# A change to a kernel

A Trainium2 kernel in raw Bass. Each change is traced through the code before it is run; then its result is given, and at the end why.

## The inputs

From the reference program:

~~~python
kernel_name = 'mk_seq_postln_d1_jaxref_r8_9aef4d'
~~~

The reference program's inputs, by name, type and shape:

~~~text
L0_attn_x: float32 [2, 2048, 128]
L0_attn_Wq: float32 [128, 512]
L0_attn_Wk: float32 [128, 512]
L0_attn_Wv: float32 [128, 128]
L0_attn_Wb: float32 [128, 4]
L0_attn_Wg: float32 [128, 128]
L0_attn_Wo: float32 [128, 128]
L0_attn_norm_w: float32 [32]
L0_ffn_gate_w: float32 [8, 128]
L0_ffn_w1: float32 [8, 128, 448]
L0_ffn_w2: float32 [8, 448, 128]
L0_ffn_w3: float32 [8, 128, 448]
~~~

## The kernel

This version passes the check below. Parts that the changes do not touch are left out, as marked.

~~~python
from contextlib import ExitStack
import numpy as np
import concourse.bass as bass
from concourse import mybir
F32 = mybir.dt.float32
F32R = mybir.dt.float32r
BF16 = mybir.dt.bfloat16
I32 = mybir.dt.int32
U32 = mybir.dt.uint32
ALU = mybir.AluOpType
ACT = mybir.ActivationFunctionType
AX = mybir.AxisListType
P = 128
B, S, D = 2, 2048, 128
H, DK, DV = 4, 128, 32
E, F, TOPK = 8, 448, 2
CAP = int(S * TOPK / E * 1.25)
FC, FT = F // P, F % P
HID = 2 * FC + 1
NT = B * S // P
NP = NT // B
U = B * H
ROWS = B * E * CAP
SPARE = 4 * P
CT = CAP // P
HALF = CAP // 2
W = D + 2
EPS = 1e-5
LG = 4
XF, XR = 5, 5
SCALE = DK ** -0.5
BLK = 16 * 32 + 16
VW = H * DV + H
XW = D + E
# ... lines 35 to 41 stand in the diff
YR, AR, VR = 4, 4, 4
def order_of_fills():
    return [(kind, p - back, part) for p in range(NP + LAST) for kind, back, part in STEP_FILLS if 0 <= p - back < NP]
FILLS = order_of_fills()
PLACE = {f: i for i, f in enumerate(FILLS)}
def bank(kind, n, part=0):
    return PLACE[kind, n, part] % 3
def group_of(n):
    return n if n < 2 else n // 2 + 1
def chunks_in(q):
    return (q,) if q < 2 else (2 * q - 2, 2 * q - 1)
def rows_in(q):
    return slice(64 * q, 64 * q + 64) if q < 2 else slice(0, P)
def at_group(what, n):
    if 0 <= n < NP and n == chunks_in(group_of(n))[-1]:
        what(group_of(n))
def at(what, n, *rest):
    if 0 <= n < NP:
        what(n, *rest)
def wait(eng, sem, value):
    if isinstance(value, int) and value <= 0:
        return
    eng.wait_ge(sem, value)
def apart(eng):
    eng.nop(nofuse=True)
class Link:
    def __init__(self, eng, sem):
        self.eng, self.sem, self.n, self.off = eng, sem, 0, 0
    def mark(self, ins):
        ins.then_inc(self.sem, 1)
        self.n += 1
        return self.n + self.off
    def until(self, value):
        self.eng.wait_ge(self.sem, value)
    def __call__(self, ins):
        self.until(self.mark(ins))
# ... lines 78 to 98 left out
def flipped(k):
    return (XB, slice(0, YT * P), slice(0, YT * P)) if k == 0 else (REST, slice(256, 512), slice(YT * P, CAP))
def build(nc, x, xT, WkT, WqT, Wvb, Wg, Wo, norm_w, gateT, w13_in, w2, out):
    xs_d = nc.dram_tensor("slots_in", (ROWS + SPARE, W), F32, kind="Internal").ap()
    x1_d = nc.dram_tensor("x1_store", (NT * P + 2 * CAP, D), F32, kind="Internal").ap()
    ad_d = nc.dram_tensor("a_diag", (U * 4, 2 * BLK), F32, kind="Internal").ap()
    xi_d = nc.dram_tensor("inv16", (2, 2, U * P, 16), F32, kind="Internal").ap()
    bd_d = nc.dram_tensor("den_store", (2, P, U), F32, kind="Internal").ap()
# ... lines 107 to 109 left out
    with ctx:
        def sb(name, shape, dt=F32):
            return ctx.enter_context(nc.sbuf_tensor(name, shape, dt))
        def sem(name):
            return ctx.enter_context(nc.semaphore(name))
        ps = ctx.enter_context(nc.psum_tensor("ps", [P, 8, 512], F32))
# ... lines 116 to 139 left out
        Nq = sb("Nq", [P, H, D])
        wvb = sb("wvb", [P, VW])
        wg = sb("wg", [P, H * DV])
        wo0 = sb("wo0", [P, D])
        wox = sb("wox", [P, XW])
        woT = sb("woT", [P, P])
        rx = sb("rx", [P, XW])
        nw = sb("nw", [P, 1])
        gt = sb("gt", [P, E])
        xTs = sb("xTs", [P, B, S])
        xk = sb("xk", [P, B, NP, D])
        y = sb("y", [P, YR, B, H, P])
        gq = sb("gq", [P, 2, B, H, P])
        PT = sb("PT", [P, 2, U, P])
        V = sb("V", [P, VR, B, H * DV])
        G = sb("G", [P, 2 * P])
        Vk = sb("Vk", [P, 2, U, DV])
        silu = sb("silu", [P, 2, 2 * P])
        ssd = sb("ssd", [P, 3, U])
        lns = sb("lns", [P, U])
        sq = sb("sq", [P, 2, U])
        eb = sb("eb", [P, 2, B, H])
        eg = sb("eg", [P, 2 * P])
        lsg = sb("lsg", [P, 2 * P])
        sg = sb("sg", [P, 2 * P])
        ab = sb("ab", [P, 256])
        denb = sb("denb", [P, 16])
        denp = sb("denp", [P, 16])
        cden = sb("cden", [P, 16])
        c2b = sb("c2b", [P, 16])
        a16 = sb("a16", [P, 16, 16])
        xs = sb("xs", [P, 2, 16, 16])
        prod = sb("prod", [P, 240])
        xi = sb("xi", [P, 2, 2 * U, 32])
        xh = sb("xh", [P, 2, U, 16])
# ... lines 175 to 181 stand in the diff
        Zs = sb("Zs", [P, B, H * DV])
        KSt = sb("KSt", [P, B, P])
        R = sb("R", [P, U, DV])
        dT = sb("dT", [P, B, P])
        dl = sb("dl", [P, U, DV])
        o = sb("o", [P, 2 * P])
        osq = sb("osq", [P, 2 * P])
        osl = sb("osl", [P, 2 * P])
        oln = sb("oln", [P, 2 * P])
        orms = sb("orms", [P, 2 * P])
        og = sb("og", [P, 2 * P])
        bst = sb("bst", [P, 2, 6])
        mv = sb("mv", [P, 2, 2])
        ve = sb("ve", [P, 2])
        vl = sb("vl", [P, 2])
        rstd = sb("rstd", [P, 2])
        x1 = sb("x1", [P, 2, B, TOPK, W])
        lg = sb("lg", [P, 2, E])
        v8 = sb("v8", [P, 2, 8])
        i8 = sb("i8", [P, 2, 8], U32)
        nm = sb("nm", [P, 2])
        e8 = sb("e8", [P, 2, 8])
        es = sb("es", [P, 2])
        idxf = sb("idxf", [P, 2, TOPK])
        oh = sb("oh", [P, 2, TOPK, E])
        M = sb("M", [P, 2, B, E], BF16)
        pr = sb("pr", [P, 2, TOPK, E])
        cnt = sb("cnt", [P, 4])
        sc = sb("sc", [P, 4])
        sl = sb("sl", [P, 4])
        sv = sb("sv", [P, 4])
        rs = sb("rs", [P, 2])
        wv = sb("wv", [P, 2, TOPK])
        slot = sb("slot", [P, 2, 4], U32)
        w13 = sb("w13", [P, 2, 2, F])
# ... lines 217 to 230 left out
        A = hb[:].rearrange("p a c t -> p (a c t)")[:, 0:AR * U * P].rearrange("p (r u t) -> p r u t", r=AR, u=U)
# ... lines 232 to 255 left out
        setup_dve = sem("setup_dve")
# ... lines 257 to 291 left out
        z64_out = sem("z64_out")
# ... lines 293 to 297 left out
        z128_out = sem("z128_out")
# ... lines 299 to 311 left out
        o_out = sem("o_out")
        sum_mm = sem("sum_mm")
        orms_out = sem("orms_out")
# ... lines 315 to 331 left out
        link_act = sem("link_act")
# ... lines 333 to 358 left out
        def tiles_of(g):
            return slice(LG * g, LG * g + LG)
# ... lines 361 to 369 left out
        def cols(n):
            return slice(n * P, n * P + P)
        @block.sync
        def _(sp):
# ... lines 374 to 386 left out
            def load_xk(k):
                some = slice(k * NP // XK_CHUNKS, (k + 1) * NP // XK_CHUNKS)
# ... lines 389 to 391 left out
            diagonal = ad_d.rearrange("b (r x) -> (b r) x", x=33)[:, 0:1].rearrange("(u p) o -> p u o", u=U)
# ... lines 393 to 408 left out
            def send_blocks(n):
# ... lines 410 to 415 left out
                for k in range(4):
                    sp.dma_start(ad_d[k::4, 0:1024].rearrange("u (r c) -> r u c", c=32),
                                 A[32 * k:32 * k + 32, n % AR, :, 32 * k:32 * k + 32]).then_inc(a_st, 16)
            def load_blocks(n):
                half = slice(64 * (n % 2), 64 * (n % 2) + 64)
# ... lines 421 to 467 left out
            for n in range(4):
# ... lines 469 to 472 left out
                else:
                    for k, tiles in enumerate((slice(0, YT), slice(YT, CT))):
# ... lines 475 to 505 left out
        def _(pe):
            mm = nc.tensor.matmul
# ... lines 508 to 516 left out
            def setup_keys():
                pe.wait_ge(wk_ld, 16)
                for h in range(H):
                    last = mm(ps[:, LV, D * h:D * h + D], wkT[:, h, :], wkT[:, h, :], start=True, stop=True)
                last.then_inc(setup_mm, 1)
            def setup_rest():
                pe.wait_ge(w_ld, 16 * (4 + H))
                for h in range(H):
                    last = mm(ps[:, ZA, D * h:D * h + D], wqT[:, h, :], wkT[:, h, :], start=True, stop=True)
                last.then_inc(setup_mm, 1)
                pe.wait_ge(consts_dve, 1)
                mm(ps[:, MB, 0:E], avg[:], gt[:], start=True, stop=True).then_inc(setup_mm, 1)
                pe.wait_ge(setup_dve, 1)
                pe.wait_ge(consts_pool, 2)
                nc.tensor.transpose(ps[:, OB, 0:P], wox[:, 0:D], ident[:]).then_inc(setup_mm, 1)
                pe.wait_ge(setup_dve, 3)
                mm(ps[:, OB, 256:256 + E], woT[:], rx[:, D:XW], start=True, stop=True).then_inc(setup_mm, 1)
            def products(to, whole, parts, n):
                if n < XF:
                    return mm(to, whole, xTs[:, :, cols(n)], start=True, stop=True)
                hi, lo = parts
                r = n % XR
                mm(to, hi, xhs[:, r], start=True, stop=False)
                mm(to, hi, xls[:, r], start=False, stop=False)
                return mm(to, lo, xhs[:, r], start=False, stop=True)
# ... lines 542 to 551 left out
            def values(n):
                to = free_bank("v", n)
                for b in range(B):
                    last = mm(ps[:, to, VW * b:VW * b + VW], xTs[:, b, cols(n)], wvb[:], start=True, stop=True)
                last.then_inc(fill_mm, 1)
            def key_key(n, b):
                pe.wait_ge(y_free, 2 * n + 2)
                to = free_bank("kk", n, b)
                mm(ps[:, to, :], xTs[:, b, cols(n)], y[:, n % YR, b].rearrange("p h t -> p (h t)"),
                   start=True, stop=True).then_inc(fill_mm, 1)
            def queries(n, g):
                if n == 0:
                    pe.wait_ge(setup_act, 2)
                to = free_bank("gq", n, g)
                for k in range(2):
                    last = products(ps[:, to, 256 * k:256 * k + 256].rearrange("p (b t) -> p b t", b=B),
                                    Nq[:, 2 * g + k, :], [w_[:, 2 * g + k, :] for w_ in Nqs], n)
                last.then_inc(fill_mm, 1)
            def key_query(n, b):
                pe.wait_ge(gq_out, 2 * n + 2)
                to = free_bank("kq", n, b)
                mm(ps[:, to, :], xTs[:, b, cols(n)], gq[:, n % 2, b].rearrange("p h t -> p (h t)"),
                   start=True, stop=True).then_inc(fill_mm, 1)
            def gate_in(n):
                to = free_bank("g", n)
                products(ps[:, to, 0:2 * P].rearrange("p (b t) -> p b t", b=B), wg[:], wgs, n).then_inc(fill_mm, 1)
            def z_32(n):
                pe.wait_ge(xh_out, n + 1)
                wait(pe, t128_out, n)
                apart(pe)
                for u in range(U):
                    for k in range(4):
                        s = slice(32 * k, 32 * k + 32)
                        last = mm(ps[s, LV, 16 * u:16 * u + 16], A[s, n % AR, u, s], xh[s, n % 2, u, :],
                                  start=True, stop=True)
                last.then_inc(z32_mm, 1)
            def w_32(n):
                pe.wait_ge(z32_out, n + 1)
                apart(pe)
                for u in range(U):
                    for k in range(4):
                        s = slice(32 * k, 32 * k + 32)
                        last = mm(ps[s, LV, 256 + 16 * u:256 + 16 * u + 16], xi[s, n % 2, u, :], z32[s, u, :],
                                  start=True, stop=True)
                last.then_inc(w32_mm, 1)
# ... lines 597 to 615 stand in the diff
                pe.wait_ge(tdiag_out, n + 1)
                pe.wait_ge(t64_out, n + 1)
                apart(pe)
# ... lines 619 to 625 stand in the diff
                pe.wait_ge(z128_out, n + 1)
                pe.wait_ge(x64_act, n + 1)
                pe.wait_ge(x64_dve, n + 1)
                apart(pe)
# ... lines 630 to 636 stand in the diff
                if p:
                    pe.wait_ge(zs_out, p)
                    pe.wait_ge(d_out, p)
                else:
                    pe.wait_ge(consts_dve, 1)
                apart(pe)
                for b in range(B):
                    for h in range(H):
                        last = mm(ps[DV * h:DV * h + DV, CB, P * b:P * b + P], Zs[:, b, DV * h:DV * h + DV],
                                  y[:, p % YR, b, h, :], start=True, stop=True)
                last.then_inc(ks_mm, 1)
            def turn_keys(p):
                pe.wait_ge(ks_out, p + 1)
                for b in range(B):
                    last = nc.tensor.transpose(ps[:, CB, 256 + P * b:256 + P * b + P], KSt[:, b, :], ident[:])
                last.then_inc(tr1_mm, 1)
            def deltas(p):
                pe.wait_ge(r_out, p + 1)
                pe.wait_ge(t128_out, p + 1)
                apart(pe)
                for u in range(U):
                    b, h = u // H, u % H
                    last = mm(ps[DV * h:DV * h + DV, CB, P * b:P * b + P], R[:, u, :], TT[:, u, :],
                              start=True, stop=True)
                last.then_inc(dT_mm, 1)
            def turn_deltas(p):
                pe.wait_ge(dT_out, p + 1)
                for b in range(B):
                    last = nc.tensor.transpose(ps[:, CB, 256 + P * b:256 + P * b + P], dT[:, b, :], ident[:])
                last.then_inc(tr2_mm, 1)
            def state_queries(p):
                wait(pe, orms_out, p)
                apart(pe)
                for b in range(B):
                    for h in range(H):
                        mm(ps[DV * h:DV * h + DV, OB, P * b:P * b + P], Zs[:, b, DV * h:DV * h + DV],
                           gq[:, p % 2, b, h, :], start=(b == 0), stop=False, skip_group_check=True)
            def new_state(p):
# ... lines 675 to 680 left out
                for b in range(B):
                    last = mm(ps[:, ZA, P * b:P * b + P], xk[:, b, p, :],
# ... lines 683 to 685 left out
            def outputs(p):
# ... lines 687 to 689 left out
                for u in range(U):
                    b, h = u // H, u % H
                    last = mm(ps[DV * h:DV * h + DV, OB, P * b:P * b + P], dl[:, u, :], PT[:, p % 2, u, :],
                              start=False, stop=True, skip_group_check=True)
                last.then_inc(o_mm, 1)
            def head_sums(p):
                pe.wait_ge(o_out, p + 1)
                mm(ps[:, OB, 256:512], heads[:], osq[:], start=True, stop=True).then_inc(sum_mm, 1)
            def project_x(p):
                if p:
                    pe.wait_ge(x1_ready, p)
                else:
                    pe.wait_ge(setup_dve, 4)
                for b in range(B):
                    mm(ps[:, MB, XW * b:XW * b + XW], xTs[:, b, cols(p)], rx[:], start=(b == 0), stop=False,
                       skip_group_check=True)
            def project(p):
                pe.wait_ge(og_out, p + 1)
                for b in range(B):
                    last = mm(ps[:, MB, XW * b:XW * b + XW], og[:, P * b:P * b + P], wox[:], start=False, stop=True,
                              skip_group_check=True)
                last.then_inc(proj_mm, 1)
            def count(p):
                if p:
                    mm(ps[:, ZA, 256:256 + B * E], rest[:], M[:, 1 - p % 2].rearrange("p b e -> p (b e)"),
# ... lines 715 to 717 left out
                mm(ps[:, ZA, 256:256 + B * E], tri[:], M[:, p % 2].rearrange("p b e -> p (b e)"),
                   start=False, stop=True, skip_group_check=True).then_inc(cum_mm, 1)
            def keep_on(n):
                for _ in range(n):
                    mm(ps[:, CB, 0:P], ident[:], ident[:], start=True, stop=True)
            setup_keys()
            pe.wait_ge(wv_ld, 16)
            pe.wait_ge(setup_act, 1)
            for p in range(NP + LAST):
                at(values, p - 1)
                at(turn_keys, p - 5)
                at(key_key, p - 1, 0)
                at(z_128, p - 5)
                at(project, p - 6)
                if p == NP + 5:
                    keep_on(9)
                at(key_query, p - 5, 1)
                at(w_128, p - 5)
                at(gate_in, p - 4)
                at(queries, p - 4, 0)
                at(deltas, p - 5)
                at(state_queries, p - 5)
                at(queries, p - 4, 1)
                at(turn_deltas, p - 5)
                at(key_key, p - 1, 1)
                if p == 1:
                    setup_rest()
                at(count, p - 6)
                if p == NP + 5:
                    keep_on(36)
                if p == 4:
                    keep_on(22)
                at(z_32, p - 4)
                at(outputs, p - 5)
                at(project_x, p - 5)
                at(keys, p, 0)
                at(w_32, p - 4)
                at(new_state, p - 5)
                at(key_query, p - 4, 0)
                at(z_64, p - 4)
                at(state_keys, p - 4)
                at(head_sums, p - 5)
                at(keys, p, 1)
                at(w_64, p - 4)
            def turn_tile(par, i):
                at, cols, _ = flipped(i // YT)
                to = cols.start + P * (i % YT)
                return nc.tensor.transpose(ps[:, at, to:to + P], xe[:, par, i, 0:D], ident[:])
            def flip_first():
                for k, tiles in enumerate((range(YT), range(YT, CT))):
                    pe.wait_ge(xe_first[k], 16)
                    for i in tiles:
                        last = turn_tile(0, i)
                    last.then_inc(xeT_mm if k else xeT_first, 1)
            def flip(n, par):
                pe.wait_ge(xe_ld[par], 8 * n + 8 * par)
                pe.wait_ge(xl_ready, 2 * n)
                wait(pe, ye_ready, CT * (n - 1))
                for i in range(CT):
                    last = turn_tile(par, i)
                last.then_inc(xeT_mm, 1)
            def hidden(n, e, we, par, first=False):
                pe.wait_ge(wl_ready, 2 * e + 2)
                if not first:
                    pe.wait_ge(xl_ready, 2 * n + 2)
                wh = w13h[:, we].rearrange("p k f -> p (k f)")
                wl = w13l[:, we].rearrange("p k f -> p (k f)")
                for s in range(8):
                    c1, c3, g = chunks_of(s)
                    cols = slice(HALF * g, HALF * g + HALF)
                    if first and s % 4 == 0:
                        pe.wait_ge(xl_ready, 1 + g)
                    for k, c in enumerate((c1, c3)):
                        if c is None:
                            continue
                        fill = fill_of(s) + k
                        old, m = (fill - 5, n) if fill >= 5 else (10 + fill if fill < 4 else 9, n - 1)
                        group, first = filled_by(old)
                        if first:
                            wait(pe, hs_ready, 8 * m + group + 1)
                        else:
                            wait(pe, h_ready, 8 * m + group + 1)
                        for t, (w_, x_) in enumerate(((wh, xeTh), (wh, xeTl), (wl, xeTh))):
                            last = mm(ps[:, HB[fill % 5], 0:HALF], w_[:, P * c:P * c + P], x_[:, par, cols],
                                      start=(t == 0), stop=(t == 2))
                    last.then_inc(h_mm, 1)
            def down(n, e, we, par, ahead=True):
# ... lines 805 to 807 left out
                def result(i, chunks, first, stop):
                    for c in chunks:
                        last = mm(result_at(i), hb[:, par, c, P * i:P * i + P], w2s[:, we, c, :],
# ... lines 811 to 819 left out
                for i in range(HALF // P):
                    for j in (i, YT + i):
                        rows_ = slice(0, FT) if j < YT else slice(FT, P)
                        last = mm(result_at(j), hb[rows_, par, FC, P * j:P * j + P], w2s[rows_, we, FC, :],
# ... lines 824 to 847 left out
        def _(act):
            link = Link(act, link_act)
            af = nc.scalar.activation
# ... lines 851 to 854 left out
            def keys_out(n, g):
                src = filled("y", n, g)
                wait(act, ks_mm, n - YR + 1)
                af(y[:, n % YR, :, 2 * g:2 * g + 2, :].rearrange("p b h t -> p h b t"),
                   ps[:, src, :].rearrange("p (h b t) -> p h b t", h=2, b=B), ACT.Copy).then_inc(y_free, 1)
            def values_out(n):
# ... lines 861 to 863 left out
                af(eb[:, n % 2], both[:, :, H * DV:VW], ACT.Exp, scale=-1.0).then_inc(den_out, 1)
                wait(act, vk_out, n - VR + 1)
                af(V[:, n % VR], both[:, :, 0:H * DV], ACT.Copy).then_inc(v_out, 1)
            def key_key_out(n, b):
                src = filled("kk", n, b)
                wait(act, z128_mm, n - AR + 1)
                af(A[:, n % AR, H * b:H * b + H, :], ps[:, src, :].rearrange("p (h t) -> p h t", h=H),
                   ACT.Copy).then_inc(a_out, 1)
            def queries_out(n, g):
                src = filled("gq", n, g)
                wait(act, o_mm, n - 1)
                af(gq[:, n % 2, :, 2 * g:2 * g + 2, :].rearrange("p b h t -> p h b t"),
                   ps[:, src, :].rearrange("p (h b t) -> p h b t", h=2, b=B), ACT.Copy).then_inc(gq_out, 1)
            def gate_out(n):
                src = filled("g", n)
                wait(act, silu_out, n)
                af(G[:], ps[:, src, 0:2 * P], ACT.Copy)
                af(eg[:], ps[:, src, 0:2 * P], ACT.Exp, scale=-1.0).then_inc(g_out, 1)
            def gate_sigmoid(n):
                act.wait_ge(g_out, n + 1)
                link(af(lsg[:], eg[:], ACT.Ln, bias=one[:]))
                af(sg[:], lsg[:], ACT.Exp, scale=-1.0).then_inc(sg_out, 1)
            def key_norms(n):
                act.wait_ge(ss_ld, 16 * n + 16)
                wait(act, vk_out, n - 1)
                link(af(lns[:], ssd[:, n % 3], ACT.Ln, bias=tiny[:]))
                af(sq[:, n % 2], lns[:], ACT.Exp, scale=0.5).then_inc(sq_out, 1)
            def deltas_out(p):
                act.wait_ge(dT_mm, p + 1)
                af(dT[:], ps[:, CB, 0:256].rearrange("p (b t) -> p b t", b=B), ACT.Copy).then_inc(dT_out, 1)
            def deltas_turned(p):
                act.wait_ge(tr2_mm, p + 1)
                wait(act, o_mm, p)
                af(dl[:].rearrange("p u d -> p (u d)"), ps[:, CB, 256:512], ACT.Copy).then_inc(d_out, 1)
            def t_diag(n):
                act.wait_ge(x32_out, n + 1)
                wait(act, dT_mm, n)
                for k in range(4):
                    s = slice(32 * k, 32 * k + 32)
                    last = af(TT[s, :, 32 * k:32 * k + 32], x32T[s, n % 2], ACT.Copy)
                last.then_inc(tdiag_out, 1)
            def x64_diag(n):
                wait(act, w128_mm, n)
                for b in range(B):
                    for k in range(2):
                        s = slice(32 * k, 32 * k + 32)
                        last = af(x64[64 * b + 32 * k:64 * b + 32 * k + 32, :, 32 * k:32 * k + 32],
                                  x32[s, H * b:H * b + H, :], ACT.Copy)
                last.then_inc(x64_act, 1)
# ... lines 913 to 924 stand in the diff
                act.wait_ge(o_mm, p + 1)
                wait(act, og_out, p)
                af(osq[:], ps[:, OB, 0:2 * P], ACT.Square)
                af(o[:], ps[:, OB, 0:2 * P], ACT.Copy).then_inc(o_out, 1)
            def head_norms(p):
                act.wait_ge(sum_mm, p + 1)
                link(af(oln[:], ps[:, OB, 256:512], ACT.Ln, scale=1.0 / DV, bias=eps[:]))
                af(orms[:], oln[:], ACT.Exp, scale=-0.5).then_inc(orms_out, 1)
            def x1_rstd(p):
                act.wait_ge(ve_out, p + 1)
                link(af(vl[:], ve[:], ACT.Ln))
                af(rstd[:], vl[:], ACT.Exp, scale=-0.5).then_inc(rstd_out, 1)
            def softmax(p):
                act.wait_ge(nm_out, p + 1)
                for j in range(2):
                    last = af(e8[:, j, :], v8[:, j, :], ACT.Exp, scale=rstd[:, j:j + 1], bias=nm[:, j:j + 1],
                              accum_out=es[:, j:j + 1])
                last.then_inc(e8_out, 1)
            def w_high(e, we, k):
                act.wait_ge(ew_ld[we], 8 * e + 16 - 8 * we)
                wait(act, h_mm, 16 * (e - 1))
                af(w13h[:, we, k, :], w13[:, we, k, :], ACT.Copy).then_inc(wh_ready, 1)
            def clear(p, i):
                k = 6 * (p - 6) + i - 2
                if 0 <= k < XS_ZEROS:
                    act.dma_start(xs_d[k * 8 * P:(k + 1) * 8 * P, :].rearrange("(p r) d -> p (r d)", p=P),
                                  zeros[:]).then_inc(xs_zero, 16)
                if k == XS_ZEROS:
                    act.dma_start(xs_d[ROWS:ROWS + SPARE, :].rearrange("(p r) d -> p (r d)", p=P),
                                  zeros[:, 0:SPARE // P * W]).then_inc(xs_zero, 16)
            def x_high(n):
                act.wait_ge(xT_ld[n * XT_CHUNKS // NP], 16)
                if n >= XF + XR:
                    act.wait_ge(fill_mm, PLACE["gq", n - XR, 1] + 1)
                af(xhs[:, n % XR], xTs[:, :, cols(n)], ACT.Copy).then_inc(xh_made, 1)
            def weights_high():
                af(Mks[0], Mk[:], ACT.Copy)
                af(wgs[0], wg[:], ACT.Copy)
                af(Nqs[0], Nq[:], ACT.Copy).then_inc(split_act, 1)
            act.wait_ge(setup_mm, 1)
            af(Mk[:].rearrange("p h d -> p (h d)"), ps[:, LV, :], ACT.Copy).then_inc(setup_act, 1)
            for p in range(NP + LAST):
                at(key_key_out, p - 3, 0)
                at(z128_copy, p - 7)
                at(t128_copy, p - 7)
                at(x1_rstd, p - 8)
                at(queries_out, p - 6, 0)
                at(deltas_out, p - 7)
                at(gate_out, p - 6)
                at(deltas_turned, p - 7)
                at(key_key_out, p - 3, 1)
                if p == 3:
                    act.wait_ge(consts_dve, 1)
                    act.wait_ge(setup_mm, 2)
                    af(Nq[:].rearrange("p h d -> p (h d)"), ps[:, ZA, :], ACT.Copy, scale=SCALE).then_inc(setup_act, 1)
                    act.wait_ge(consts_pool, 1)
                at(softmax, p - 8)
                at(gate_sigmoid, p - 6)
                at(key_norms, p - 5)
                clear(p, 0)
                at(queries_out, p - 6, 1)
                if p == 6:
                    act.wait_ge(setup_act, 2)
                    weights_high()
                clear(p, 1)
                at(outputs_out, p - 7)
                at(t_diag, p - 6)
                clear(p, 2)
                if p - 7 == NP - 1:
                    w_high(0, 0, 0)
                at(keys_out, p - 2, 0)
                at(head_norms, p - 7)
                if p - 7 == NP - 1:
                    w_high(0, 0, 1)
                clear(p, 3)
                at(keys_out, p - 2, 1)
                at(x64_diag, p - 6)
                clear(p, 4)
                at(values_out, p - 2)
                if p > XF:
                    at(x_high, p - 1)
                clear(p, 5)
            def turn_first():
                for k in (0, 1):
                    act.wait_ge(xeT_mm if k else xeT_first, 1)
                    at, cols, to = flipped(k)
                    af(xeTh[:, 0, to], ps[:, at, cols], ACT.Copy).then_inc(xeT_ready, 1)
            def turn(n, par):
                act.wait_ge(xeT_mm, n + 1)
                wait(act, h_mm, 8 * (n - 1))
                for k in (1, 0):
                    at, cols, to = flipped(k)
                    af(xeTh[:, par, to], ps[:, at, cols], ACT.Copy).then_inc(xeT_ready, 1)
            def gate(n, s):
                act.wait_ge(h_mm, 8 * n + s + 1)
                wait(act, h_ready, 8 * n + s - 3)
                src, to = (slice(0, P), slice(0, P)) if s % 4 else (slice(0, FT), slice(FT, P))
                af(hs[to, s % 4, :], ps[src, HB[fill_of(s) % 5], 0:HALF], ACT.Silu).then_inc(hs_ready, 1)
            def y_out(n, par):
                wait(act, y_back[par], CT * (8 * n - 8 * par))
                act.wait_ge(row_ready, n + 1)
                for i in range(CT):
                    if i in (0, YT):
                        act.wait_ge(y_mm, 2 * n + 1 + i // YT)
                    af(ye[:, par, i, :], result_at(i), ACT.Identity,
                       scale=gs[:, par, i:i + 1]).then_inc(ye_ready, 1)
            def unit(e, we, par, ahead=True):
                n = 2 * e + par
                for s in range(8):
                    gate(n, s)
                    if ahead and s == 5:
                        w_high(e + 1, 1 - we, par)
# ... lines 1037 to 1050 left out
            def normal(g):
                act.wait_ge(scale_ready, place_of(g, BY_ACT))
                for t in range(SCALED[g]):
                    rows = rows_l[:, LG * g + t, :]
                    last = af(rows, rows, ACT.Identity, scale=rstd_l[:, g, t:t + 1], bias=off_l[:, g, t:t + 1])
                last.then_inc(last_ready, 1)
            def root(g):
                act.wait_ge(var_ready, g + 1)
                link(af(ln_l[:, g], ve_l[:, g], ACT.Ln))
                af(rstd_l[:, g], ln_l[:, g], ACT.Exp, scale=-0.5).then_inc(rstd_ready, 1)
# ... lines 1061 to 1068 left out
        def _(dve):
            link = Link(dve, link_dve)
            v = nc.vector
            for t in (TT, xi, Zs, x64):
# ... lines 1073 to 1080 left out
            link(v.tensor_scalar(high[:], pcol[:], 1.0 / 16, None, ALU.mult))
            link(v.tensor_scalar(low[:], high[:], -1.0, 1.0, ALU.mult, ALU.add))
            link(v.tensor_copy(pcol[:], pidx[:]))
            for k in range(4):
                link(v.tensor_scalar(spare[:, k:k + 1], pcol[:], float(ROWS + P * k), None, ALU.add))
                link(v.tensor_scalar(shift[:, k:k + 1], spare[:, k:k + 1], -1.0, float(k // TOPK * CAP - 1),
                                     ALU.mult, ALU.add))
            for k in range(2 * CT):
                v.tensor_scalar(spare_y[:, k // CT, k % CT:k % CT + 1], pcol[:], float(NT * P + P * k), None, ALU.add)
            v.tensor_copy(tri[:], upper[:])
            v.tensor_scalar(rest[:], upper[:], -1.0, 1.0, ALU.mult, ALU.add)
            v.tensor_copy(rx[:, 0:D], ident[:]).then_inc(consts_dve, 1)
            def prepare():
                dve.wait_ge(w_ld, 16 * (4 + H))
                v.tensor_scalar(wox[:, 0:D], wo0[:], nw[:], None, ALU.mult).then_inc(setup_dve, 1)
                dve.wait_ge(setup_mm, 3)
                v.tensor_tensor(rx[:, D:XW], gt[:], ps[:, MB, 0:E], ALU.subtract).then_inc(setup_dve, 1)
                dve.wait_ge(setup_mm, 4)
                v.tensor_copy(woT[:], ps[:, OB, 0:P]).then_inc(setup_dve, 1)
                dve.wait_ge(setup_mm, 5)
                v.tensor_copy(wox[:, D:XW], ps[:, OB, 256:256 + E]).then_inc(setup_dve, 1)
            def inverse_in(n):
                dve.wait_ge(xi_ld[n % 2], 16 * (n // 2) + 16)
                wait(dve, z32_mm, n - 1)
                wait(dve, z64_mm, n - 1)
                wait(dve, tdiag_out, n - 1)
                v.tensor_scalar(x32T[:, n % 2, :, 0:16], xi[:, n % 2, U:2 * U, 0:16], low[:], None, ALU.mult)
                v.tensor_scalar(xh[:, n % 2], xi[:, n % 2, U:2 * U, 0:16], high[:], None, ALU.mult).then_inc(xh_out, 1)
            def z32_copy(n):
                dve.wait_ge(z32_mm, n + 1)
                wait(dve, w32_mm, n)
                v.tensor_scalar(z32[:], ps[:, LV, 0:128].rearrange("p (u c) -> p u c", u=U), low[:], None,
                                ALU.mult).then_inc(z32_out, 1)
            def x32_copy(n):
                dve.wait_ge(w32_mm, n + 1)
                dve.wait_ge(xh_out, n + 1)
                link(v.tensor_tensor(x32T[:, n % 2, :, 16:32], xh[:, n % 2],
                                     ps[:, LV, 256:384].rearrange("p (u c) -> p u c", u=U), ALU.subtract))
                wait(dve, w64_mm, n)
                wait(dve, x64_act, n)
                v.transpose(x32[:].rearrange("p u c -> p (u c)"),
# ... lines 1122 to 1145 stand in the diff
                v.tensor_copy(KSt[:], ps[:, CB, 0:256].rearrange("p (b t) -> p b t", b=B)).then_inc(ks_out, 1)
            def residues(p):
                dve.wait_ge(tr1_mm, p + 1)
                dve.wait_ge(vk_out, p + 1)
                wait(dve, dT_mm, p)
                v.tensor_tensor(R[:], Vk[:, p % 2], ps[:, CB, 256:512].rearrange("p (u d) -> p u d", u=U),
                                ALU.subtract).then_inc(r_out, 1)
            def state_copy(p):
                dve.wait_ge(z_mm, p + 1)
                v.tensor_copy(Zs[:], ps[:, ZA, 0:256].rearrange("p (b c) -> p b c", b=B)).then_inc(zs_out, 1)
            def scale_blocks(q):
                n, r = chunks_in(q)[-1], rows_in(q)
                for m in chunks_in(q):
                    dve.wait_ge(den_ld[m % 2], 16 * (m // 2) + 16)
                link(v.tensor_scalar(denp[r], denb[r], 1.0, None, ALU.add))
                dve.wait_ge(ab_ld, 16 * n + 16)
                link(v.scalar_tensor_tensor(out=cden[r], in0=ab[r, 0:256:17], scalar=1e-12, in1=denp[r], op0=ALU.add,
                                            op1=ALU.mult))
                if q > 1:
                    dve.wait_ge(solved, q - 1)
                    dve.wait_ge(xi_st, 16 * (n - 1))
                link(v.reciprocal(c2b[r], cden[r]))
                v.tensor_tensor(a16[r], ab[r].rearrange("p (r c) -> p r c", c=16), bc(c2b[r], 2, 16), ALU.mult)
                v.tensor_tensor(xs[r, 0], id16[r], bc(c2b[r], 2, 16), ALU.mult).then_inc(c2_out, 1)
            def solve_first():
                dve.wait_ge(c2_out, 1)
                r = rows_in(0)
                for j in range(15):
                    m = 15 - j
                    pr_ = prod[r, 0:m * (j + 1)].rearrange("p (i c) -> p i c", c=j + 1)
                    link(v.tensor_tensor(pr_, bc(a16[r, j + 1:, j], 2, j + 1), bc(xs[r, 0, j, 0:j + 1], 1, m), ALU.mult))
                    link(v.tensor_tensor(xs[r, 0, j + 1:, 0:j + 1], xs[r, 0, j + 1:, 0:j + 1], pr_, ALU.subtract))
                v.tensor_copy(xs[r, 1], xs[r, 0].rearrange("p r c -> p c r")).then_inc(solved_first, 1)
            def masked(n, b):
                dve.wait_ge(fill_mm, PLACE["kq", n, b] + 1)
                wait(dve, o_mm, n - 1)
                v.tensor_tensor(PT[:, n % 2, H * b:H * b + H, :],
                                ps[:, bank("kq", n, b), :].rearrange("p (h t) -> p h t", h=H),
                                bc(upper[:], 1, H), ALU.mult).then_inc(pt_out, 1)
            def gated_values(p):
                dve.wait_ge(o_out, p + 1)
                dve.wait_ge(silu_out, p + 1)
                v.tensor_tensor(osl[:], o[:], silu[:, p % 2], ALU.mult).then_inc(osl_out, 1)
            def gated_out(p):
                dve.wait_ge(osl_out, p + 1)
                dve.wait_ge(orms_out, p + 1)
                v.tensor_tensor(og[:], osl[:], orms[:], ALU.mult).then_inc(og_out, 1)
            def rows_of(b):
                return ps[:, MB, XW * b:XW * b + D]
            def normalise(p):
# ... lines 1196 to 1198 left out
                logits = link.mark(v.tensor_copy(lg[:], ps[:, MB, 0:2 * XW].rearrange("p (j c) -> p j c", j=2)[:, :, D:XW]))
# ... lines 1200 to 1219 left out
            def offsets(p):
                dve.wait_ge(rstd_out, p + 1)
                v.scalar_tensor_tensor(out=nm[:], in0=v8[:, :, 0], scalar=-1.0, in1=rstd[:], op0=ALU.mult,
                                       op1=ALU.mult).then_inc(nm_out, 1)
            def x1_out(p, which=range(2)):
# ... lines 1225 to 1229 left out
                for j in which:
                    last = v.tensor_scalar(x1[:, p % 2, j, :, 0:D], bc(rows_of(j), 1, TOPK), mv[:, j, 0:1],
                                           rstd[:, j:j + 1], ALU.subtract, ALU.mult)
                if 1 in which:
                    last.then_inc(x1_ready, 1)
            def place(p):
                dve.wait_ge(cum_mm, p + 1)
                acc = ps[:, ZA, 256:256 + B * E].rearrange("p (j e) -> p j e", j=B)
                v.tensor_tensor(pr[:], oh[:], bc(acc, 2, TOPK), ALU.mult).then_inc(acc_read, 1)
# ... lines 1239 to 1241 left out
                link(v.scalar_tensor_tensor(out=sl[:], in0=idxf[:].rearrange("p j k -> p (j k)"), scalar=float(B * CAP),
                                            in1=sc[:], op0=ALU.mult, op1=ALU.add))
                link(v.scalar_tensor_tensor(out=sv[:], in0=cnt[:], scalar=float(CAP), in1=sl[:], op0=ALU.is_le,
                                            op1=ALU.mult))
# ... lines 1246 to 1248 left out
                link(v.tensor_tensor(wv[:], e8[:, :, 0:TOPK], bc(rs[:], 2, TOPK), ALU.mult))
                v.scalar_tensor_tensor(out=x1[:, p % 2, :, :, D + 1], in0=cnt[:].rearrange("p (j k) -> p j k", j=B),
                                       scalar=float(CAP), in1=wv[:], op0=ALU.is_le,
                                       op1=ALU.mult).then_inc(slot_ready, 1)
# ... lines 1253 to 1304 left out
            def gated(n, par, s):
# ... lines 1306 to 1309 left out
                rows_ = slice(0, P) if c3 else slice(FT, P)
                at = HB[(fill_of(s) + (1 if c3 else 0)) % 5]
                to = rows_ if c3 or g else slice(0, FT)
                v.tensor_tensor(hb[to, par, c, HALF * g:HALF * g + HALF], ps[rows_, at, 0:HALF], hs[rows_, s % 4, :],
                                ALU.mult).then_inc(h_ready, 1)
            def rows(n, par, first=False):
# ... lines 1316 to 1323 left out
                link(v.tensor_tensor(row_k[:], row_m[:], filled_s[:], ALU.mult))
# ... lines 1325 to 1359 left out
            def offset(g):
                dve.wait_ge(rstd_ready, g + 1)
                v.scalar_tensor_tensor(out=off_l[:, g], in0=mv_l[:, g, :, 0], scalar=-1.0, in1=rstd_l[:, g],
                                       op0=ALU.mult, op1=ALU.mult).then_inc(scale_ready, 1)
# ... lines 1364 to 1373 left out
            def normal(g):
                dve.wait_ge(rstd_ready, g + 1)
                apart(dve)
                for t in range(SCALED[g], LG):
                    rows = rows_l[:, LG * g + t, :]
                    last = v.tensor_scalar(rows, rows, mv_l[:, g, t, 0:1], rstd_l[:, g, t:t + 1],
                                           ALU.subtract, ALU.mult)
# ... lines 1381 to 1391 left out
        def _(pool):
# ... lines 1393 to 1414 left out
            def solve(q):
                pool.wait_ge(c2_out, q + 1)
                r = rows_in(q)
                for j in range(15):
                    m = 15 - j
                    pr_ = prod[r, 0:m * (j + 1)].rearrange("p (i c) -> p i c", c=j + 1)
                    link(g.tensor_tensor(pr_, bc(a16[r, j + 1:, j], 2, j + 1), bc(xs[r, 0, j, 0:j + 1], 1, m), ALU.mult))
# ... lines 1422 to 1440 left out
            def silu_of(n):
                pool.wait_ge(sg_out, n + 1)
                wait(pool, og_out, n - 1)
                g.tensor_tensor(silu[:, n % 2], G[:], sg[:], ALU.mult).then_inc(silu_out, 1)
            def scaled_values(n):
# ... lines 1446 to 1448 left out
                g.tensor_tensor(Vk[:, n % 2], V[:, n % VR].rearrange("p j (h d) -> p (j h) d", h=H),
                                bc(sq[:, n % 2], 2, DV), ALU.mult).then_inc(vk_out, 1)
# ... lines 1451 to 1478 left out
            for n in BY_POOL:
                pool.wait_ge(rstd_ready, n + 1)
                apart(pool)
                for t in range(SCALED[n], LG):
                    rows = rows_l[:, LG * n + t, :]
                    last = g.tensor_scalar(rows, rows, mv_l[:, n, t, 0:1], rstd_l[:, n, t:t + 1],
                                           ALU.subtract, ALU.mult)
# ... lines 1486 to 1509 left out
~~~

## The check

Each version is built for the chip and then run in the instruction-level simulator with its race detector on. The run must end, and the outputs must be finite and agree with the reference within bounds. A version can fail by a data race, a semaphore race, a deadlock, NaN or inf, wrong values, a read of memory that it has not written, or a refusal by the build. The simulator fills memory that was never written with NaN and refuses most reads of bytes that still belong to an earlier tile. The race detector takes semaphore waits and drains, with what follows from them, as order. Queue order serves between TensorE's matmuls and transposes, except in the row-tile case below; on another engine it does not order a compute instruction's write after an earlier compute instruction's read, whatever the distance. It also counts as data races, when nothing orders them, two engines on one PSUM bank and 32-partition quadrant, reads included; two matmuls from different row tiles of one tiling mode into one bank and quadrant; and two Pool instructions in which different Q7 cores both read or both write the same 16 partitions, the cores being counted from each operand's start partition. A wait on an engine's compute instruction covers its earlier compute instructions. Most reads of SBUF or PSUM bytes last written under another tensor's name are refused, padding included.

## Change 1, to the kernel above

~~~diff
--- before.py
+++ after.py
@@ -35,7 +35,7 @@
 XS_ZEROS = ROWS // P // 8
 XT_CHUNKS = 4
 XK_CHUNKS = 4
-LV, ZA, CB, OB, MB = 3, 4, 5, 6, 7
+LV, OB, ZA, CB, MB = 3, 4, 5, 6, 7
 STEP_FILLS = (("v", 1, 0), ("kk", 1, 0), ("kq", 5, 1), ("g", 4, 0), ("gq", 4, 0), ("gq", 4, 1), ("kk", 1, 1),
               ("y", 0, 0), ("kq", 4, 0), ("y", 0, 1))
 LAST = 9
@@ -175,7 +175,7 @@
         z32 = sb("z32", [P, U, 16])
         x32T = sb("x32T", [P, 2, U, 32])
         x32 = sb("x32", [P, U, 32])
-        z64 = sb("z64", [P, U, 32])
+        z64 = sb("z64", [P, H, 32])
         x64 = sb("x64", [P, H, 64])
         z128 = sb("z128", [P, H, 64])
         TT = sb("TT", [P, U, P])
@@ -597,19 +597,26 @@
             def z_64(n):
                 pe.wait_ge(x32_out, n + 1)
                 apart(pe)
-                for u in range(U):
+                for h in range(H):
                     for m in range(2):
                         s, t = slice(64 * m, 64 * m + 32), slice(64 * m + 32, 64 * m + 64)
-                        last = mm(ps[s, LV, 32 * u:32 * u + 32], A[t, n % AR, u, s], x32T[t, n % 2, u, :],
+                        mm(ps[s, LV, 256 + 32 * h:288 + 32 * h], A[t, n % AR, h, s], x32T[t, n % 2, h, :],
+                           start=True, stop=True)
+                        last = mm(ps[t, LV, 256 + 32 * h:288 + 32 * h], A[s, n % AR, H + h, t], x32[s, H + h, :],
                                   start=True, stop=True)
                 last.then_inc(z64_mm, 1)
             def w_64(n):
                 pe.wait_ge(z64_out, n + 1)
+                if n:
+                    pe.wait_ge(o_out, n)
+                else:
+                    pe.wait_ge(setup_dve, 4)
                 apart(pe)
-                for u in range(U):
+                for h in range(H):
                     for m in range(2):
-                        s = slice(64 * m, 64 * m + 32)
-                        last = mm(ps[s, LV, 256 + 32 * u:256 + 32 * u + 32], x32[s, u, :], z64[s, u, :],
+                        s, t = slice(64 * m, 64 * m + 32), slice(64 * m + 32, 64 * m + 64)
+                        mm(ps[s, LV, 32 * h:32 * h + 32], x32[s, h, :], z64[s, h, :], start=True, stop=True)
+                        last = mm(ps[s, OB, 32 * h:32 * h + 32], z64[t, h, :], x32T[t, n % 2, H + h, :],
                                   start=True, stop=True)
                 last.then_inc(w64_mm, 1)
             def z_128(n):
@@ -619,7 +626,7 @@
                 for h in range(H):
                     for b in range(B):
                         u, s = H * b + h, slice(64 * b, 64 * b + 64)
-                        last = mm(ps[s, LV, 64 * h:64 * h + 64], A[64:128, n % AR, u, 0:64], TT[64:128, u, 64:128],
+                        last = mm(ps[s, LV, 256 + 64 * h:320 + 64 * h], A[64:128, n % AR, u, 0:64], TT[64:128, u, 64:128],
                                   start=True, stop=True)
                 last.then_inc(z128_mm, 1)
             def w_128(n):
@@ -630,7 +637,7 @@
                 for h in range(H):
                     for b in range(B):
                         s = slice(64 * b, 64 * b + 64)
-                        last = mm(ps[s, LV, 256 + 64 * h:256 + 64 * h + 64], x64[s, h, :], z128[s, h, :],
+                        last = mm(ps[s, LV, 64 * h:64 * h + 64], x64[s, h, :], z128[s, h, :],
                                   start=True, stop=True)
                 last.then_inc(w128_mm, 1)
             def state_keys(p):
@@ -913,12 +920,12 @@
             def z128_copy(n):
                 act.wait_ge(z128_mm, n + 1)
                 wait(act, w128_mm, n)
-                af(z128[:], ps[:, LV, 0:256].rearrange("p (h c) -> p h c", h=H), ACT.Copy).then_inc(z128_out, 1)
+                af(z128[:], ps[:, LV, 256:512].rearrange("p (h c) -> p h c", h=H), ACT.Copy).then_inc(z128_out, 1)
             def t128_copy(n):
                 act.wait_ge(w128_mm, n + 1)
                 for b in range(B):
                     last = af(TT[0:64, H * b:H * b + H, 64:128],
-                              ps[64 * b:64 * b + 64, LV, 256:512].rearrange("p (h c) -> p h c", h=H), ACT.Copy,
+                              ps[64 * b:64 * b + 64, LV, 0:256].rearrange("p (h c) -> p h c", h=H), ACT.Copy,
                               scale=-1.0)
                 last.then_inc(t128_out, 1)
             def outputs_out(p):
@@ -1122,24 +1129,22 @@
                             x32T[:, n % 2].rearrange("p u c -> p (u c)")).then_inc(x32_out, 1)
             def z64_copy(n):
                 dve.wait_ge(z64_mm, n + 1)
-                for m in range(2):
-                    s = slice(64 * m, 64 * m + 32)
-                    last = v.tensor_copy(z64[s], ps[s, LV, 0:256].rearrange("p (u c) -> p u c", u=U))
-                last.then_inc(z64_out, 1)
+                v.tensor_scalar(z64[:], ps[:, LV, 256:384].rearrange("p (h c) -> p h c", h=H), -1.0, None,
+                                ALU.mult).then_inc(z64_out, 1)
             def t64_copy(n):
                 dve.wait_ge(w64_mm, n + 1)
                 wait(dve, dT_mm, n)
                 for m in (1, 0):
                     s = slice(64 * m, 64 * m + 32)
-                    last = v.tensor_scalar(TT[s, :, 64 * m + 32:64 * m + 64],
-                                           ps[s, LV, 256:512].rearrange("p (u c) -> p u c", u=U), -1.0, None, ALU.mult)
+                    last = v.tensor_copy(
+                        TT[s, :, 64 * m + 32:64 * m + 64].rearrange("p (b h) c -> p b h c", b=B),
+                        ps[s, LV:OB + 1, 0:128].rearrange("p b (h c) -> p b h c", h=H))
                 last.then_inc(t64_out, 1)
             def x64_turned(n):
                 dve.wait_ge(t64_out, n + 1)
                 wait(dve, w128_mm, n)
-                for u in range(U):
-                    b, h = u // H, u % H
-                    last = v.transpose(x64[64 * b + 32:64 * b + 64, h, 0:32], TT[0:32, u, 32:64])
+                for b in range(B):
+                    last = v.transpose(x64[64 * b + 32:64 * b + 64, :, 0:32], TT[0:32, H * b:H * b + H, 32:64])
                 last.then_inc(x64_dve, 1)
             def keys_read(p):
                 dve.wait_ge(ks_mm, p + 1)
~~~

### Trace

1. The hunks in order.
   - Bank constants become LV 3, OB 4, ZA 5, CB 6, MB 7.
   - `z64` shrinks from [P, U, 32] to [P, H, 32].
   - `z_64` moves to LV 256:384 and writes all four quadrants. It takes batch 1 from `A[s, ..., H + h, t]` and `x32`.
   - `w_64` gains waits on `o_out` / `setup_dve`. It writes batch 0 to LV 0:128 and batch 1 to OB 0:128, and reads `x32T` for batch 1.
   - `z_128` and `w_128` swap LV halves, and `z128_copy` and `t128_copy` follow.
   - `z64_copy` becomes one negating instruction over 128 partitions.
   - `t64_copy` reads two banks at once.
   - `x64_turned` issues 2 transposes instead of 8.

2. Bank renumbering. Is the new order needed, and does it collide? `ps[s, LV:OB+1, 0:128]` spans banks 3 and 4, which are now adjacent. Fill banks are `PLACE % 3`, so 0 to 2. The five names still cover 3 to 7 once each. HB, XB and REST are defined in lines left out, so their use in the expert phase cannot be checked. Nothing printed breaks.

3. Algebra of `z_64` / `w_64`. Batch 0: z[s] = A[t,s]ᵀ·x32T[t], negated in `z64_copy`, then x32[s]ᵀ·z[s] in `w_64`. That is the old product with the sign moved earlier, and `t64_copy` drops its -1.0.
   Batch 1: z[t] = A[s,t]ᵀ·x32[s]. `key_key` gives xᵢᵀMxⱼ with M built by `mm(..., wkT[:, h, :], wkT[:, h, :])`, which is symmetric, so A[s,t]ᵀ = A[t,s]. Then z64[t]ᵀ·x32T[t] = -x32[s]ᵀ·A[t,s]ᵀ·x32T[t], the same s×t block. `A` is copied unmasked by `key_key_out`, so block (s,t) holds real data. The values agree.

4. Row tiles in `z_64`. For m=0, LV quadrant 0 takes row tile 32 and quadrant 32 takes row tile 0. For m=1, quadrant 64 takes row tile 96 and quadrant 96 takes row tile 64. Each quadrant sees one row tile, so no pair collides.
   In `w_64`, LV quadrant 0 is fed from row 0 and OB quadrant 0 from row 32; quadrant 64 has rows 64 and 96, again in separate banks. Earlier LV writes are separated by `x32_out` and `z64_out`, which wait on DVE reads that follow those matmuls.

5. LV halves. `z_64` overwrites 256:384, last read by `x32_copy`, and waits `x32_out`. `w_64` overwrites 0:128, read by `z32_copy`, which precedes `w_32`. `z_128` writes 256:512 after `t64_out`, past both `z64_copy` and `t64_copy`. `w_128` writes 0:256 after `z128_out`. `z_32` of the next chunk waits `t128_out`. The swap is consistent.

6. Initialised reads. `z64_copy` reads 128 partitions of LV 256:384. `z_64` writes s and t for both m and h=0..3 at 256+32h, so all 128×128 elements are present. `t64_copy` reads only s quadrants of LV and OB at 0:128, all written by `w_64`.

7. Buffer reuse. `z64_copy(n+1)` waits `z64_mm` n+2, an increment later on PE than `w_64(n)`, so that reader is covered. `x32` is overwritten in `x32_copy` behind `wait(dve, w64_mm, n)`.
   `x32T[n%2]` now has a later reader, `w_64(n)`. `inverse_in(n+2)` waits only `z64_mm` n+1. `x32_copy(n+1)` on the same engine waits `w64_mm` n+1 and covers it if it comes first in the DVE loop. That loop is left out, so this stays unproved in print.

8. `t64_copy` and `x64_turned`. The source is [32, 2, 4, 32] and the destination TT[s, u = b·H+h, ...] splits to the same shape; banks are steps in the free dimension. The DVE transpose works on 32×32 blocks, per the Trainium skill's VectorE page, and each of the four h gives one block. The strided 3-D operand is less usual than the flattened one in `x32_copy`, but nothing printed refuses it.

9. The new OB accesses: who else uses OB 4 when `w_64` writes it? Take PE step p=10. The order is `outputs(5)`, ..., `w_32(6)`, `new_state(5)`, `key_query(6,0)`, `z_64(6)`, `state_keys(6)`, `head_sums(5)`, `keys(10,1)`, `w_64(6)`.
   `head_sums(5)` waits `o_out` 6 and writes OB 256:512, all partitions. ACT then runs `head_norms(5)`: wait `sum_mm` 6, then `Ln` reading `ps[:, OB, 256:512]`, then `Exp` incrementing `orms_out`.

10. What orders `w_64(6)` after that Ln read? Its waits are `z64_out` 7 and `o_out` 6. `o_out` 6 is incremented by `outputs_out(5)`, before `head_sums(5)` even issues; PE had already waited for that same value two calls earlier. So the added wait orders nothing against `head_norms(5)`.
    `keys(10,1)` waits for its fill bank, last holding `("kk", 9, 1)` three places back. That fill's ACT reader is `key_key_out(9,1)` in ACT step 12, early in the step, while `head_norms(5)` comes late in step 12. This gives no order either.

11. Could `z64_out` 7 carry it? Only if DVE runs `gated_out(5)`, which waits `orms_out` 6, ahead of `z64_copy(6)`. The DVE loop is left out. On PE, `z_64(6)` precedes `head_sums(5)`, and `og_out` is first needed at `project(5)` in the next step, after `z_128(6)` needs `t64_out`. So the natural DVE order puts `z64_copy(6)` before `gated_out(5)`. The contrast is `state_queries`: it guards its OB write with `wait(pe, orms_out, p)`, the count that covers the Ln read, and `w_64` has no such line.

12. Consequence. The columns differ (0:128 written, 256:512 read), but the bank and quadrants 0 and 64 are the same. The Trainium skill's PSUM page says two engines on one bank and quadrant at once collide even at disjoint columns. The check counts that as a data race whether or not the timing overlaps. It can first arise at n=1, between `w_64(1)` and `head_norms(0)`. At n=0, `setup_dve` 4 covers the setup reads.

13. The other side of OB: `state_queries(6)` writes OB in step 11 after `z_128(6)`, which waited `t64_out` 7, so the `t64_copy(6)` read is past. `outputs_out(5)` reads are past by `o_out`. Only the head-norm read is open.

14. Ranking. The unordered PE write against ACT's Ln read of bank OB is the leading fault, on a loop path met in every chunk from n=1. The `x32T` question and the 3-D transpose are minor. The one escape is an unseen DVE order that carries `orms_out` into `z64_out`. The forecast is a data race reported on PSUM bank OB.

Verdict before the run: it fails with a data race (chance of passing: 17 in 100).

### Result

The version failed with a data race.

~~~text
PsumBankConflict: PSUM bank conflict (core 0): Activation READ(ps) and the earlier PE WRITE(ps) both use PSUM bank 4, partitions 0-31, and nothing orders them: the earlier instruction is PE instruction #345 and engine Activation is only synchronized with PE instructions through #333.
Prior Instruction I-1081 :  PE Matmult out=[dt.float32@ps_set+2080:[[4096, 32], [1, 32]]] in=[dt.float32@x32T_set+16800:[[512, 32], [1, 32]], dt.float32@z64_set+4128:[[128, 32], [1, 32]]] start_tensor_calc=True stop_tensor_calc=True tile_size=(32, 32) tile_position=(32, 0) 
Current Instruction I-5982 : ACT Activation wait:S[sum_mm]>=1 out=[dt.float32@oln_set:[[256, 128], [1, 256]]] in=[dt.float32@ps_set+2304:[[4096, 128], [1, 256]], dt.float32@eps_set:[[1, 128], [1, 1]], 0.03125, 0] func=ActivationFunctionType.Ln  update:S[link_act]++1
~~~

## Trying a fix

Steps 9 to 12 found it: the message's PE write to bank 4 is `w_64(1)`, row tile 32, and its ACT read is `head_norms(0)`'s `Ln`. `w_64` needs `orms_out` n instead. Step 7's `x32T` reader needs `w64_mm` n - 1 in `inverse_in`.

~~~diff
--- before.py
+++ after.py
@@ -609,5 +609,5 @@
                 pe.wait_ge(z64_out, n + 1)
                 if n:
-                    pe.wait_ge(o_out, n)
+                    pe.wait_ge(orms_out, n)
                 else:
                     pe.wait_ge(setup_dve, 4)
@@ -1110,5 +1110,5 @@
                 dve.wait_ge(xi_ld[n % 2], 16 * (n // 2) + 16)
                 wait(dve, z32_mm, n - 1)
-                wait(dve, z64_mm, n - 1)
+                wait(dve, w64_mm, n - 1)
                 wait(dve, tdiag_out, n - 1)
                 v.tensor_scalar(x32T[:, n % 2, :, 0:16], xi[:, n % 2, U:2 * U, 0:16], low[:], None, ALU.mult)
~~~

`orms_out` n covers both of ACT's earlier OB reads, and `head_sums(n - 1)` already stands ahead of `w_64(n)` on PE, so printed order shows no cycle. `t64_copy` inherits the order through `w64_mm`. `w64_mm` n - 1 also covers the old `z64_mm` wait. The risk is a deadlock if the unseen DVE loop places `inverse_in(n)` before `z64_copy(n - 2)`, which is unlikely, or a hidden refusal of the 3-D transpose. Chance of passing: 82 in 100.

The patched version passed the check.

The run confirms that the two edits together satisfy the check; it was not run on a chip. The `orms_out` wait cures the fault and gives up overlap between `w_64(n)` and `head_norms(n - 1)`. The `inverse_in` edit guesses at the left-out DVE loop: "needs" is unproven, and where `t64_copy(n - 2)` comes first it is redundant. "both" miscounts: `outputs_out` reads OB twice, `head_norms` once.

## Why change 1 failed

The deciding rule, in the check and the Trainium skill's PSUM page, is that two engines on one bank and quadrant, with nothing to keep them apart, conflict even at disjoint columns. Before the change `w_64` wrote only LV, so it had no pair with the head norms in OB.

A run of the failing version on a chip could go wrong as well: the PSUM page reports `PSUM_COLLISION` and wrong read data when such accesses overlap. No run on a chip is shown here.

The trace in hindsight. Steps 9 to 12 decided it and hold: the guard counted an earlier stage of the same chain, and the contrast with `state_queries` in step 11 pointed to the right count.

Step 11 rested on the DVE loop, which is left out; the result shows that this loop does not carry `orms_out` into `z64_out` for this pair. Step 13 left out a second pair: DVE's `t64_copy(n)` also reads OB in quadrants 0 and 64, and the rule counts reads against reads, so it too must be ordered against the `Ln` of `head_norms(n - 1)`. No printed line of the failing version does that, and the left-out DVE loop may or may not; in the patched version the order follows through `w64_mm`. Step 7's `x32T` reuse also rested on it and stays undecided here, since the patched version changes that wait. The patched version keeps the bank renumbering of step 2 and the batched transpose of step 8, so the check accepts both.

To carry over. When a matmul output moves into a PSUM bank shared with another chain, list every access, read or write, that other engines make to that bank and quadrant at any column, and check that each is ordered before or after the matmul, and before or after the copy that reads its output if that runs on another engine. Where a new wait is to put the matmul after them, its count must cover the last of them, not only an earlier stage of the same chain.
